# A change to a kernel

A Trainium2 kernel in raw Bass. Each change is traced through the code before it is run; then its result is given, and at the end why.

## The inputs

From the reference program:

~~~python
kernel_name = 'mk_cond_resid_d4_seqx_r2_c4d35f'
~~~

The reference program's inputs, by name, type and shape:

~~~text
x: float32 [16, 512, 512]
cond_1024: float32 [16, 512]
L0_cond_W1: float32 [512, 512]
L0_cond_b1: float32 [512]
L0_cond_W2: float32 [512, 512]
L0_cond_b2: float32 [512]
L1_cond_Wx: float32 [512, 512]
L1_cond_Wh: float32 [512, 512]
L1_cond_b: float32 [512]
L2_cond_W_f: float32 [512, 512]
L2_cond_b_f: float32 [512]
L2_cond_W_i: float32 [512, 512]
L2_cond_b_i: float32 [512]
L2_cond_W_h: float32 [512, 512]
L2_cond_b_h: float32 [512]
L3_cond_base_layer: float32 [512, 512]
L3_cond_w1: float32 [512, 512]
L3_cond_b1: float32 [512]
L3_cond_w2: float32 [512, 8192]
L3_cond_b2: float32 [8192]
L3_cond_ln_g: float32 [512]
L3_cond_ln_b: float32 [512]
~~~

## The kernel

This version passes the check below. Parts that the changes do not touch are left out, as marked.

~~~python
from contextlib import ExitStack
import concourse.bass as bass
from concourse import mybir
P = 128
B, T, D = 16, 512, 512
C = D // P
TS = 32
NBLK = T // TS
TOK = B * TS
RANK = 8
PADB = 32
EPS2 = 1e-8
# ... lines 13 to 16 left out
F32, F32R, F16, I32 = mybir.dt.float32, mybir.dt.float32r, mybir.dt.float16, mybir.dt.int32
ALU, ACT, AX = mybir.AluOpType, mybir.ActivationFunctionType, mybir.AxisListType
HEAD = 4
QUOTA = 6
# ... lines 21 to 23 left out
LAST_GROUPS = [("f", 0), ("i", 0), ("c", 0), ("f", 1), ("i", 1), ("c", 1), ("f", 2), ("i", 2), ("f", 3), ("i", 3), ("c", 2), ("c", 3)]
# ... lines 25 to 49 left out
def build(nc, x, cond, W1, b1, W2, b2, Wx, Wh, bx, Wf, bf, Wi, bi, Wc, bc, base, w1, c1, w2, c2, ln_g, ln_b, out):
    with ExitStack() as keep:
        def sb(name, shape, dt=F32):
            return keep.enter_context(nc.sbuf_tensor(name, shape, dt))
        ident = sb("ident", [P, P])
        condT = sb("condT", [P, C, PADB])
        x2_d, g_d, n_d = (nc.dram_tensor(s, [B, P, C, T], F32, kind="Internal").ap() for s in ("x2_d", "g_d", "n_d"))
        xa_d = nc.dram_tensor("xa_d", [RANK, B, D], F32, kind="Internal").ap()
        xb_d = nc.dram_tensor("xb_d", [B, 2 * RANK, D], F32, kind="Internal").ap()
        xnat = sb("xnat", [P, C, D])
        xnew = sb("xnew", [P, C, TOK])
        xt0 = sb("xt0", [P, C, TOK])
# ... lines 62 to 70 stand in the diff
    return steps[:].rearrange("p t c b -> p (t c b)").rearrange("p (c d) -> p c d", c=C)
def recurrence(nc, v):
# ... lines 73 to 78 stand in the diff
        def ps(name, shape):
            return ctx.enter_context(nc.psum_tensor(name, shape, F32))
        def sem(name):
# ... lines 82 to 94 stand in the diff
        with ExitStack() as early:
            stage = [early.enter_context(nc.sbuf_tensor(f"stage{e}", [P, C, D], F32)) for e in range(2)]
# ... lines 97 to 103 stand in the diff
        bank = [ps(f"bank{i}", [P, TOK]) for i in range(4)]
        trb = [ps(f"trb{i}", [P, TOK]) for i in range(2)]
        recb, aux = ps("recb", [P, TOK]), ps("aux", [P, TOK])
        rec = recb[:, 0:C * 2 * B].rearrange("p (c a b) -> p c a b", c=C, a=2)
        turned = recb[:, 2 * P:3 * P]
        lrp = [aux, bank[0], aux, bank[1]]
# ... lines 110 to 114 left out
        raw = {"1": by_chunk(hbuf), "2": by_chunk(xw[1]), "f": stage[0][:], "i": stage[1][:],
               "c": gates[:, 0:C]}
        wT1, wT2, wx, wh, w1h = xt[1][:], gn[:], xt[0][:], gates[:, 0:C], by_chunk(xw[1])
        ring = [flat(stage[0][:]), flat(stage[1][:]), flat(gates[:, 0:C])]
        c2s = gn
        lr = [rbuf[:, e, :].rearrange("p (r d) -> p r d", r=RANK) for e in range(2)]
        crow, cent, ae = sb("crow", [B, D]), sb("cent", [B, D]), sb("ae", [B, D])
        lng, lnb = sb("lng", [B, D]), sb("lnb", [B, D])
        row = sb("row", [1, 3, D])
# ... lines 124 to 127 left out
        hT, hgT = sb("hT", [P, C, PADB]), sb("hgT", [P, C, PADB])
        (d_cond, d_w1, d_w2, d_wx, d_wh, d_f, d_i, d_c, d_rows, d_ln, d_h1, d_bias, d_c2) = (
            sem("p_" + s) for s in "d_cond d_w1 d_w2 d_wx d_wh d_f d_i d_c d_rows d_ln d_h1 d_bias d_c2".split())
        d_ring, d_lr = [sem(f"p_d_ring{e}") for e in range(3)], [sem(f"p_d_lr{e}") for e in range(2)]
        (s_id, s_one, s_pad, s_cols, s_colsT, s_wt, s_w1T, s_w1Tv, s_w2T, s_w2Tv, s_z, s_zc, s_v, s_sg, s_turn, s_turned, s_ln, s_ae,
         s_mx, s_amx, s_wh, s_wxh, s_wxl, s_wt3, s_w3h, s_w3l, s_hyp, s_lr) = (
# ... lines 134 to 139 stand in the diff
        (s_tr, s_x1, s_x1h, s_x1l, s_mv, s_xp, s_xw, s_rec, s_pre0, s_pre, s_h, s_hs, s_x2, s_x2h, s_x2l, s_f, s_i, s_c, s_fs, s_is,
         s_gs, s_r, s_fr, s_in, s_g, s_n, s_h0) = (
            sem("r_" + s) for s in ("s_tr s_x1 s_x1h s_x1l s_mv s_xp s_xw s_rec s_pre0 s_pre s_h s_hs s_x2 s_x2h s_x2l s_f s_i s_c s_fs s_is "
                                    "s_gs s_r s_fr s_in s_g s_n s_h0").split())
        UP = C
        def cnt(j, per, pos):
            i, q = j
            return i * (2 * per) + (q * per + pos)
# ... lines 148 to 151 left out
        FIRST, LAST = (0, 0), (NBLK // 2 - 1, 1)
        def first(j, n=0):
# ... lines 154 to 156 left out
        def _(sp):
            def load_x(t0):
                for a in range(C):
                    sp.dma_start(xnat[:, a, :], x[a * P // TS:(a + 1) * P // TS, bass.ds(t0, TS), :]).then_inc(d_x, 16)
            def spill(dst, src, b, m, done):
                sp.dma_start(dst[:, :, m, bass.ds(b[0] * (2 * TS) + b[1] * TS, TS)].rearrange("b p t -> p b t"),
                             src.rearrange("p (b t) -> p b t", t=TS)).then_inc(done, 16)
# ... lines 164 to 167 left out
            def spill_gn(b, m):
                sp.wait_ge(s_g, cnt(b, C, UP + m + 1))
# ... lines 170 to 182 left out
            def weight(dst, src, done):
                sp.dma_start(dst, src.rearrange("(c p) d -> p c d", p=P)).then_inc(done, 16)
# ... lines 185 to 193 left out
            def factors_out(g):
                sp.wait_ge(s_lr, g + 1)
                for e in range(C):
                    src, d0 = lr[g % 2][e * PADB:e * PADB + B], (g % 2 * C + e) * (D // RANK)
# ... lines 198 to 219 left out
            sp.wait_ge(s_wh, 8)
# ... lines 221 to 224 left out
            for g in range(C):
                for e in range(C):
                    q = g * C + e
                    sp.dma_start(c2s[e * PADB:(e + 1) * PADB, g, :],
                                 as_row(v["c2"][q * D:(q + 1) * D]).to_broadcast([PADB, D])).then_inc(d_c2, 16)
# ... lines 230 to 236 left out
            load_x(3 * TS)
            factors_out(C - 1)
            spill_x2(FIRST)
            with sp.Fori(0, NBLK // 2 - 2) as i:
                for j, ahead in (((i, 1), 4), ((i + 1, 0), 5)):
                    middle(j, i * (2 * TS) + ahead * TS)
                    head(nxt(j))
            i = NBLK // 2 - 2
            middle((i, 1), 0)
            head((i + 1, 0))
            middle((i + 1, 0), None)
            head(LAST)
# ... lines 249 to 263 stand in the diff
                sp.wait_ge(s_n, cnt(LAST, C, UP + m + 1))
                spill(n_d, n_last[:, m, :], LAST, m, d_last)
            sp.wait_ge(d_x, 16 * C * (NBLK + 1))
            for e in range(2):
                sp.wait_ge(d_lr[e], 16 * C * 3)
            sp.wait_ge(d_bias, 64)
        @block.tensor
        def _(pe):
            def transpose(p, m, a):
                if m == 0 and a == 0:
                    pe.wait_ge(d_x, cnt(p, 16 * C, 16 * C))
                if a == 0 and (m >= 2 or not first(p)):
                    pe.wait_ge(s_x1, cnt(p, C, m - 1))
                done = nc.tensor.transpose(trb[m % 2][:, a * P:(a + 1) * P], xnat[:, a, m * P:(m + 1) * P], ident[:])
                if a == C - 1:
                    done.then_inc(s_tr, 1)
            def step(j, t):
                pe.wait_ge(s_hs, cnt(j, TS, t + 1))
# ... lines 282 to 289 left out
            def left_by_pass(n, b):
                kind, m = GROUPS[3 * C + n]
                pe.wait_ge({"f": s_fs, "i": s_is, "c": s_n}[kind], cnt(b, C, m + 1))
# ... lines 293 to 350 left out
            def first_block():
                at = 0
# ... lines 353 to 372 left out
            def steps(j, lo, hi, l2=True, prep=True):
                b = prv(j) if not first(j) else None
                for t in range(lo, hi):
# ... lines 376 to 378 left out
                    at, end = t * QUOTA, (t + 1) * QUOTA
# ... lines 380 to 485 left out
        def _(act):
# ... lines 487 to 514 left out
            def gate(b, kind, m, n=None):
                n = GROUPS.index((kind, m)) if n is None else n
                made, done, buf = (s_f, s_fs, fbuf) if kind == "f" else (s_i, s_is, ibuf)
# ... lines 518 to 520 left out
            def forget_share(b, m):
                act.wait_ge(s_fr, cnt(b, C, UP + m + 1))
                if first(b, NBLK - 1):
                    dst = g_last[:, m, :]
                else:
                    act.wait_ge(d_g[m % 2], cnt(b, 16 * C // 2, 16 * (m // 2) + 16))
                    dst = gst[:, m % 2, :]
# ... lines 528 to 577 left out
            for c in range(C):
                nc.scalar.copy(split["x"][0][:, c, :], wx[:, c, :]).then_inc(s_wxh, 1)
# ... lines 580 to 591 left out
            act.wait_ge(s_wh, 8)
            act.reg_load(unscale, whs[0:1, 3:4].bitcast(I32))
# ... lines 594 to 598 left out
            with act.Fori(0, NBLK // 2 - 1) as i:
                sigmoid_table()
                for j in ((i, 1), (i + 1, 0)):
                    steps(j, HEAD, TS)
                    steps(nxt(j), 0, HEAD)
            sigmoid_table()
            steps(LAST, HEAD, TS, prep=False)
# ... lines 606 to 625 stand in the diff
                pool.wait_ge(s_x1h, cnt(p, C, m + 1))
                nc.gpsimd.tensor_tensor(x1lo[:, m, :], xnew[:, m, :], x1hi[:, m, :].bitcast(F32), ALU.subtract).then_inc(s_x1l, 1)
            def x2_low(b, m):
                pool.wait_ge(s_x2h, cnt(b, C, m + 1))
                nc.gpsimd.tensor_tensor(x2lo[:, m, :], xt[b[1]][:, m, :], x2hi[:, m, :].bitcast(F32), ALU.subtract).then_inc(s_x2l, 1)
            def add_h(j, s):
                pool.wait_ge(s_h, cnt(j, 2 * TS, 2 * STAGE * (s + 1)))
                if s == 0:
                    pool.wait_ge(s_mv, cnt(j, C, C))
                xs = xt[j[1]][:].rearrange("p c (b t) -> p c b t", t=TS)[:, :, :, s * STAGE:(s + 1) * STAGE]
                nc.gpsimd.tensor_tensor(xs, xs, hbuf[:, s * STAGE:(s + 1) * STAGE].rearrange("p t c b -> p c b t"), ALU.add).then_inc(s_x2, 1)
            def shares(b, m):
                pool.wait_ge(s_r, cnt(b, C * PIECES, PIECES * (m + 1)))
                nc.gpsimd.tensor_tensor(ibuf[:, m % 2, :], ibuf[:, m % 2, :], rbuf[:, m % 2, :], ALU.mult).then_inc(s_in, 1)
                forget_part(b, m)
# ... lines 641 to 648 stand in the diff
                    shares(prv(b), C - 1)
                for m in range(C):
                    x2_low(b, m)
            def middle(j, l2=True, prep=True):
                p = nxt(nxt(j))
                b = prv(j) if not first(j) else None
# ... lines 655 to 658 left out
                if l2:
                    shares(b, 0)
                if prep:
                    x1_low(p, 1)
                if l2:
                    shares(b, 1)
# ... lines 665 to 672 left out
            nc.gpsimd.memset(ident[:], 0.0).then_inc(s_id, 1)
# ... lines 674 to 677 left out
            for c in range(C):
                pool.wait_ge(s_wxh, c + 1)
                nc.gpsimd.tensor_tensor(split["x"][1][:, c, :], wx[:, c, :], split["x"][0][:, c, :].bitcast(F32), ALU.subtract).then_inc(s_wxl, 1)
# ... lines 681 to 683 left out
            nc.gpsimd.partition_all_reduce(whs[:, 1:2], whs[:, 0:1], P, bass.bass_isa.ReduceOp.max).then_inc(s_amx, 1)
# ... lines 685 to 687 left out
            head((0, 1), l2=False)
            with pool.Fori(0, NBLK // 2 - 1) as i:
                for j in ((i, 1), (i + 1, 0)):
                    middle(j)
                    head(nxt(j))
            middle(LAST, prep=False)
# ... lines 694 to 704 stand in the diff
                dve.wait_ge(s_tr, cnt(p, C, m + 1))
                if not first(p):
                    dve.wait_ge(s_mv, cnt(prv(p), C, m + 1))
                    dve.wait_ge(s_x1l, cnt(prv(p), C, C if first(p, 1) else m + 1))
                nc.vector.tensor_tensor(xnew[:, m, :].rearrange("p (b t) -> p b t", t=TS), trb[m % 2][:].rearrange("p (b t) -> p b t", t=TS),
                                        gate2[:, m, :].unsqueeze(2).to_broadcast([P, B, TS]), ALU.mult).then_inc(s_x1, 1)
            def gate_sum(b, m):
                dve.wait_ge(s_fs, cnt(b, C, UP + m + 1))
                dve.wait_ge(s_is, cnt(b, C, UP + m + 1))
                dve.wait_ge(s_in, cnt(b, C, UP + m - 1))
                dve.wait_ge(s_fr, cnt(b, C, UP + m - 1))
                nc.vector.scalar_tensor_tensor(rbuf[:, m % 2, :], fbuf[:, m % 2, :], EPS2, ibuf[:, m % 2, :], ALU.add, ALU.add).then_inc(s_gs, 1)
# ... lines 717 to 721 left out
            def new_info(b, m, n=None):
                n = GROUPS.index(("c", m)) if n is None else n
                dve.wait_ge(s_c, cnt(b, C, UP + m + 1))
                dve.wait_ge(s_in, cnt(b, C, UP + m + 1))
                if first(b, NBLK - 1):
                    dst = n_last[:, m, :]
                else:
                    dve.wait_ge(d_n[m % 2], cnt(b, 16 * C // 2, 16 * (m // 2) + 16))
                    dst = nst[:, m % 2, :]
                nc.vector.scalar_tensor_tensor(dst, bank[n % 4][:], bias["c"][:, m:m + 1], ibuf[:, m % 2, :],
                                               ALU.add, ALU.mult).then_inc(s_n, 1)
# ... lines 733 to 749 left out
            def factors(g):
# ... lines 751 to 754 left out
                nc.vector.tensor_tensor(lr[g % 2], lrp[g][:].rearrange("p (d r) -> p r d", r=RANK),
                                        c2s[:, g, :].rearrange("p (d r) -> p r d", r=RANK), ALU.add).then_inc(s_lr, 1)
# ... lines 757 to 771 left out
            def steps(j, lo, hi, l2=True, prep=True, early=DVE_EARLY, late=DVE_LATE, work=work):
                for t in range(lo, hi):
                    if t == 0:
                        dve.wait_ge(s_xw, cnt(j, C, C))
                    dve.wait_ge(s_rec, cnt(j, TS, t + 1))
                    nc.vector.tensor_tensor(pre0[:], rec[:, :, 0, :], xw[j[1]][:, t], ALU.add).then_inc(s_pre0, 1)
                    dve.wait_ge(s_pre0, cnt(j, TS, t + 1))
                    nc.vector.tensor_tensor(pre[:], rec[:, :, 1, :], pre0[:], ALU.add).then_inc(s_pre, 1)
                    for item in early.get(t, []):
                        work(j, t, item, l2, prep)
                    dve.wait_ge(s_h, cnt(j, 2 * TS, 2 * t + 2))
# ... lines 783 to 788 stand in the diff
            for n, s in enumerate((s_c, s_fs, s_is, s_fr, s_in, s_g, s_n)):
                nc.vector.memset(pre0[:, 0, n:n + 1], 0.0).then_inc(s, UP)
            for n, s in enumerate(d_g + d_n):
                nc.vector.memset(pre0[:, 1, n:n + 1], 0.0).then_inc(s, 16)
            dve.wait_ge(d_cond, 16)
            nc.vector.tensor_reduce(stat[:, 0:1], crow[:], axis=AX.X, op=ALU.add).then_inc(s_ln, 1)
            dve.wait_ge(s_ln, 1)
            nc.vector.scalar_tensor_tensor(cent[:], stat[:, 0:1].to_broadcast([B, D]), -1.0 / D, crow[:], ALU.mult, ALU.add).then_inc(s_ln, 1)
            dve.wait_ge(s_cols, 1)
            dve.wait_ge(s_pad, 2)
            nc.vector.tensor_copy(condT[:, :, 0:B], cols).then_inc(s_colsT, 1)
            dve.wait_ge(s_ln, 3)
            nc.vector.tensor_scalar(stat[:, 2:3], stat[:, 1:2], 1.0 / D, LN_EPS, ALU.mult, ALU.add).then_inc(s_ln, 1)
# ... lines 802 to 807 left out
            nc.vector.tensor_tensor(hg[:], z, sg[:], ALU.mult).then_inc(s_v, 1)
# ... lines 809 to 815 left out
            nc.vector.scalar_tensor_tensor(cent[:], cent[:], stat[:, 0:1], lng[:], ALU.mult, ALU.mult).then_inc(s_ln, 1)
            dve.wait_ge(s_ln, 7)
            nc.vector.tensor_tensor(ae[:], cent[:], lnb[:], ALU.add).then_inc(s_ae, 1)
            dve.wait_ge(s_turn, 2)
            by_batch = turned.rearrange("p (c b) -> p c b", c=C)[:, :, 0:B]
            nc.vector.tensor_scalar(gate2[:], by_batch, 2.0, None, ALU.add).then_inc(s_turned, 1)
# ... lines 822 to 827 left out
            nc.vector.tensor_reduce(whs[:, 0:1], wh, axis=AX.XY, op=ALU.max, apply_absolute_value=True).then_inc(s_mx, 1)
            for m in range(2, C):
                dve.wait_ge(s_x1h, m + 1)
                nc.vector.tensor_tensor(x1lo[:, m, :], xnew[:, m, :], x1hi[:, m, :].bitcast(F32), ALU.subtract).then_inc(s_x1l, 1)
            dve.wait_ge(s_amx, 1)
            nc.vector.tensor_scalar(whs[:, 2:3].bitcast(I32), whs[:, 1:2].bitcast(I32), 0x7F800000, None, ALU.bitwise_and).then_inc(s_wh, 1)
            dve.wait_ge(s_wh, 1)
            nc.vector.tensor_scalar(whs[:, 0:1], whs[:, 2:3], 2.0 ** -100, 2.0 ** 120, ALU.max, ALU.min).then_inc(s_wh, 1)
            dve.wait_ge(s_wh, 2)
            nc.vector.tensor_scalar(whs[:, 3:4], whs[:, 0:1], 2.0 ** -14, None, ALU.mult).then_inc(s_wh, 1)
            nc.vector.tensor_scalar(whs[:, 1:2].bitcast(I32), whs[:, 0:1].bitcast(I32), -1, 254 << 23, ALU.mult, ALU.add).then_inc(s_wh, 1)
# ... lines 839 to 847 stand in the diff
            nc.vector.tensor_scalar(sbx[:], sbx[:], whs[:, 2:3], None, ALU.mult).then_inc(s_wh, 1)
            dve.wait_ge(s_turn, 3)
            nc.vector.tensor_scalar(h0wh[:], by_batch, whs[:, 2:3], None, ALU.mult).then_inc(s_turned, 1)
            dve.wait_ge(s_xw, C)
            dve.wait_ge(s_turned, 3)
            nc.vector.tensor_tensor(xw[0][:, 0], xw[0][:, 0], h0wh[:], ALU.add).then_inc(s_h0, 1)
            dve.wait_ge(s_h0, 1)
            steps(FIRST, 0, TS, early=DVE_FIRST_EARLY, late=DVE_FIRST_LATE, work=lambda j, t, item, l2, prep: first_work(item))
            steps((0, 1), 0, HEAD, early={}, late=DVE_SECOND_LATE, work=lambda j, t, item, l2, prep: first_work(item))
            with dve.Fori(0, NBLK // 2 - 1) as i:
                for j in ((i, 1), (i + 1, 0)):
                    steps(j, HEAD, TS)
                    steps(nxt(j), 0, HEAD)
            steps(LAST, HEAD, TS, prep=False)
            for m in range(C // 2, C):
                dve.wait_ge(s_x2h, cnt(LAST, C, m + 1))
                nc.vector.tensor_tensor(x2lo[:, m, :], xt[1][:, m, :], x2hi[:, m, :].bitcast(F32), ALU.subtract).then_inc(s_lowd, 1)
# ... lines 865 to 894 stand in the diff
            return ctx.enter_context(nc.sbuf_tensor(name, shape, dt))
        def ps(name, shape):
            return ctx.enter_context(nc.psum_tensor(name, shape, F32))
        def sem(name):
            return ctx.enter_context(nc.semaphore(name))
        NT = T // P
        PAIR = 2 * RANK
# ... lines 902 to 911 stand in the diff
        xa = sb("xa", [P, C, B, PAIR], F32R)
        xag = [sb(f"xag{q}", [P, C, 3 * GRP], F32R) for q in range(2)]
        xbr = [sb(f"xbr{q}", [YR, D]) for q in range(2)]
# ... lines 915 to 921 stand in the diff
        d_xa = sem("t_d_xa")
        d_g, d_n, d_x, d_xb = ([sem(f"t_d_{s}{q}") for q in range(2)] for s in ("g", "n", "x", "xb"))
        d_out = [sem(f"t_d_out{t}") for t in range(NT)]
        (s_zero, s_xat, s_xah, s_xal, s_xag, s_P, s_S, s_u, s_xp, s_H, s_x3, s_x3h, s_lowd, s_lowp, s_xbh, s_xbl,
         s_yp, s_yh, s_yl, s_op, s_o) = (
            sem("t_" + s) for s in ("s_zero s_xat s_xah s_xal s_xag s_P s_S s_u s_xp s_H s_x3 s_x3h s_lowd s_lowp s_xbh s_xbl "
                                    "s_yp s_yh s_yl s_op s_o").split())
        def cnt(b, per, pos):
            i, q = b
            return i * (2 * per) + (q * per + pos)
        def nxt(b):
            return (b[0], 1) if b[1] == 0 else (b[0] + 1, 0)
        def number(b):
            return b[0] * 2 + b[1]
# ... lines 936 to 939 left out
        def _(sp):
            streams = ((gin, g_d, d_g), (nin, n_d, d_n), (xin, x2_d, d_x))
            def load(q, b):
                for dst, src, done in streams:
                    sp.dma_start(dst[q], src[bass.ds(b, 1)].rearrange("a p c t -> (a p) c t")).then_inc(done[q], 16)
            def load_factor(q, b):
                for g in range(3):
                    sp.dma_start(grp(xbr[q], g), xb_d[bass.ds(b, 1), :, :].rearrange("a r d -> (a r) d")).then_inc(d_xb[q], 16)
            def load_ahead(b):
                sp.wait_ge(s_P, cnt(b, C, C))
                sp.wait_ge(s_S, cnt(b, C, C))
                sp.wait_ge(s_u, cnt(b, C, C))
                sp.wait_ge(s_xp, cnt(b, C, C))
# ... lines 953 to 955 left out
            def store(b):
                for t in range(NT):
                    sp.wait_ge(s_o, cnt(b, NT, NT + t + 1))
                    sp.dma_start(out[bass.ds(number(b), 1), t * P:(t + 1) * P, :].rearrange("a p d -> (a p) d"), oout[:, t, :]).then_inc(d_out[t], 16)
            sp.dma_start(xar[:], xa_d.rearrange("r b d -> (r b) d")).then_inc(d_xa, 16)
            sp.wait_ge(d_x2, 16 * C * NBLK)
            sp.dma_start(xin[1], x2_d[1]).then_inc(d_x[1], 16)
# ... lines 963 to 965 left out
            sp.wait_ge(d_last, 16 * 2 * C)
# ... lines 967 to 972 left out
            for q in range(2):
                store((B // 2 - 2, q))
            for q in range(2):
                store((B // 2 - 1, q))
            for t in range(NT):
# ... lines 978 to 997 stand in the diff
                nc.vector.tensor_tensor(X[b[1]][:, m, :], X[b[1]][:, m, :], U[b[1]][:, m, :], ALU.add).then_inc(s_x3, 1)
            def x3_low(b, m):
                dve.wait_ge(s_x3h, cnt(b, C, m + 1))
                nc.vector.tensor_tensor(x3lo[b[1]][:, m, :], X[b[1]][:, m, :], x3hi[b[1]][:, m, :].bitcast(F32), ALU.subtract).then_inc(s_lowd, 1)
            def factor_low(b):
                dve.wait_ge(s_xbh, cnt(b, 1, 1))
                nc.vector.tensor_tensor(grp(xbs[b[1]], 1), grp(xbr[b[1]], 1), grp(xbs[b[1]], 1).bitcast(F32), ALU.subtract).then_inc(s_xbl, 1)
            def y_low(b):
                dve.wait_ge(s_yh, cnt(b, 1, 1))
                nc.vector.tensor_tensor(grp(ys[b[1]], 2), grp(yp[b[1]], 2), grp(ys[b[1]], 2).bitcast(F32), ALU.subtract).then_inc(s_yl, 1)
            def body(b, ahead=True, behind=None):
                for m in range(C):
                    if ahead:
                        scans(nxt(b), m)
                    sum_u(b, m)
                    if m == 1 and behind:
                        y_low(behind)
                    if m == C - 1:
                        factor_low(b)
# ... lines 1017 to 1036 stand in the diff
                body((i, 1), True, (i, 0))
                body((i + 1, 0), True, (i, 1))
            body((B // 2 - 1, 1), False, (B // 2 - 1, 0))
            y_low((B // 2 - 1, 1))
        @block.gpsimd
        def _(pool):
            def times_n(b, m):
                q = b[1]
                if m == 0:
                    pool.wait_ge(d_n[q], b[0] * 16 + 16)
                pool.wait_ge(s_S, cnt(b, C, m + 1))
                nc.gpsimd.tensor_tensor(U[q][:, m, :], nin[q][:, m, :], Sb[:, m % 2, :], ALU.mult).then_inc(s_u, 1)
            def add_P(b, m):
                q = b[1]
                if m == 0:
                    pool.wait_ge(d_x[q], b[0] * 16 + 16)
                pool.wait_ge(s_P, cnt(b, C, m + 1))
                nc.gpsimd.tensor_tensor(X[q][:, m, :], xin[q][:, m, :], Pb[:, m % 2, :], ALU.add).then_inc(s_xp, 1)
            def x3_low(b, m):
                pool.wait_ge(s_x3h, cnt(b, C, m + 1))
                nc.gpsimd.tensor_tensor(x3lo[b[1]][:, m, :], X[b[1]][:, m, :], x3hi[b[1]][:, m, :].bitcast(F32), ALU.subtract).then_inc(s_lowp, 1)
            def body(b, ahead=True, before=None):
                if before:
                    pool.wait_ge(s_x3, cnt(before, C, C))
                    pool.wait_ge(s_lowd, cnt(before, LOW_BY_DVE, LOW_BY_DVE))
                for m in range(C):
                    if ahead:
                        times_n(nxt(b), m)
                        add_P(nxt(b), m)
                    if m >= LOW_BY_DVE:
# ... lines 1067 to 1074 stand in the diff
            for m in range(C):
                times_n((0, 1), m)
                add_P((0, 1), m)
            with pool.Fori(0, B // 2 - 1) as i:
                body((i, 1), True, (i, 0))
                body((i + 1, 0), True, (i, 1))
            body((B // 2 - 1, 1), False)
        @block.scalar
        def _(act):
            def free(b):
                act.wait_ge(s_op, cnt(b, NT, NT))
            def x3_high(b, m):
                act.wait_ge(s_x3, cnt(b, C, m + 1))
                nc.scalar.copy(x3hi[b[1]][:, m, :], X[b[1]][:, m, :]).then_inc(s_x3h, 1)
            def factor_high(b):
                act.wait_ge(d_xb[b[1]], b[0] * 48 + 48)
                nc.scalar.copy(xbs[b[1]][:], xbr[b[1]][:]).then_inc(s_xbh, 1)
            def factor_groups(b):
                nc.scalar.copy(xag[b[1]][:].rearrange("p c (g r) -> p c g r", r=GRP)[:, :, :, 0:PAIR],
                               xa[:, :, bass.ds(number(b), 1), :].to_broadcast([P, C, 3, PAIR])).then_inc(s_xag, 1)
            def y_high(b):
                act.wait_ge(s_yp, cnt(b, 1, 1))
                nc.scalar.copy(ys[b[1]][:], yp[b[1]][0:YR, :]).then_inc(s_yh, 1)
            def put_out(b, t):
                act.wait_ge(s_op, cnt(b, NT, 2 * NT + t + 1))
                act.wait_ge(d_out[t], number(b) * 16 + 16)
                nc.scalar.copy(oout[:, t, :], outp[t][:]).then_inc(s_o, 1)
            def body(b, behind=None):
                free(b)
                factor_groups(b)
                factor_high(b)
                for m in range(C):
                    x3_high(b, m)
                    if m == 0 and behind:
                        y_high(behind)
                    for t in ({2: (0,), 3: (1, 2, 3)}.get(m, ()) if behind else ()):
                        put_out(behind, t)
            act.wait_ge(s_xat, 1)
            nc.scalar.copy(xa[:, :, :, 0:RANK], xat[:].rearrange("p c r b -> p c b r")).then_inc(s_xah, 1)
            act.wait_ge(s_yl, 2)
            act.wait_ge(s_xal, 1)
            body((0, 0))
            with act.Fori(0, B // 2 - 1) as i:
                body((i, 1), (i, 0))
                body((i + 1, 0), (i, 1))
            body((B // 2 - 1, 1), (B // 2 - 1, 0))
            y_high((B // 2 - 1, 1))
            for t in range(NT):
                put_out((B // 2 - 1, 1), t)
        @block.tensor
        def _(pe):
            def product(b, t):
                q = b[1]
                pe.wait_ge(s_o, cnt(b, NT, t + 1))
                tok = slice(t * P, (t + 1) * P)
                for m in range(C):
                    for e, (a, w) in enumerate(((x3hi[q], bhi), (x3lo[q], bhi), (x3hi[q], blo))):
                        nc.tensor.matmul(outp[t][:], a[:, m, tok], w[:, m, :], start=(m == 0 and e == 0), stop=False)
            def low_rank(b, t):
                q = b[1]
                nc.tensor.matmul(outp[t][:], ys[q][:, t * P:(t + 1) * P], xbs[q][:], start=False, stop=True).then_inc(s_op, 1)
# ... lines 1136 to 1139 left out
            with pe.Fori(0, B // 2) as i:
                for q in range(2):
# ... lines 1142 to 1144 left out
                    pe.wait_ge(s_lowd, cnt(b, LOW_BY_DVE, LOW_BY_DVE))
                    pe.wait_ge(s_lowp, cnt(b, C - LOW_BY_DVE, C - LOW_BY_DVE))
# ... lines 1147 to 1179 left out
~~~

## The check

Each version is built for the chip and then run in the instruction-level simulator with its race detector on. The run must end, and the outputs must be finite and agree with the reference within bounds. A version can fail by a data race, a semaphore race, a deadlock, NaN or inf, wrong values, a read of memory that it has not written, or a refusal by the build. The simulator fills memory that was never written with NaN and refuses most reads of bytes that still belong to an earlier tile.

## Change 1, to the kernel above

~~~diff
--- before.py
+++ after.py
@@ -62,9 +62,13 @@
         xw = [sb(f"xw{q}", [P, TS, C, B]) for q in range(2)]
         hbuf = sb("hbuf", [P, TS, C, B])
         wx_hi, wx_lo = sb("wx_hi", [P, C, D], F32R), sb("wx_lo", [P, C, D], F32R)
+        U0, X0 = sb("U0", [P, C, T]), sb("X0", [P, C, T])
+        Sb, Pb = sb("Sb", [P, 2, T]), sb("Pb", [P, 2, T])
+        const = sb("const", [P, 2])
         gin, nin, xin, braw = [xnew[:], by_chunk(xw[0])], [by_chunk(hbuf), by_chunk(xw[1])], [xt0[:], xnat[:]], xnat[:]
         bhi, blo = wx_hi, wx_lo
         d_x2, d_last = (keep.enter_context(nc.semaphore(s)) for s in ("d_x2", "d_last"))
+        one, zero = (const[:, e:e + 1].to_broadcast([P, T]) for e in range(2))
         recurrence(nc, locals())
         tail(nc, locals())
 def by_chunk(steps):
@@ -73,6 +77,7 @@
     x, ident, condT = v["x"], v["ident"], v["condT"]
     x2_d, g_d, n_d, xa_d, xb_d = (v[k] for k in "x2_d g_d n_d xa_d xb_d".split())
     xnat, xnew, xw, hbuf, gin, nin, xin, braw, bhi, blo = (v[k] for k in "xnat xnew xw hbuf gin nin xin braw bhi blo".split())
+    U0, X0, Sb, Pb, const, one, zero = (v[k] for k in "U0 X0 Sb Pb const one zero".split())
     with ExitStack() as ctx:
         def sb(name, shape, dt=F32):
             return ctx.enter_context(nc.sbuf_tensor(name, shape, dt))
@@ -82,13 +87,13 @@
             return ctx.enter_context(nc.semaphore(name))
         split = {k: (sb(f"{k}_hi", [P, C, D], F32R), sb(f"{k}_lo", [P, C, D], F32R)) for k in "fic"}
         split["x"] = v["wx_hi"], v["wx_lo"]
-        wh_hi, wh_lo = sb("wh_hi", [P, C, D], F16), sb("wh_lo", [P, C, D], F16)
+        wh_hi, wh_lo = (b[:].bitcast(F16).rearrange("p e (f d) -> p (e f) d", d=D) for b in (Sb, Pb))
         whs = sb("whs", [P, 4])
         sbx = sb("sbx", [P, C])
         bias = {k: sb(f"bias_{k}", [P, C]) for k in "fic"}
         h0wh = sb("h0wh", [P, C, B])
         gate2 = sb("gate2", [P, C, B])
-        xt = [v["xt0"], sb("xt1", [P, C, TOK])]
+        xt = [v["xt0"], U0]
         with ExitStack() as late:
             g_last, n_last = (late.enter_context(nc.sbuf_tensor(s, [P, C, TOK], F32)) for s in ("g_last", "n_last"))
         x1hi, x1lo = sb("x1hi", [P, C, TOK], F32R), sb("x1lo", [P, C, TOK], F32R)
@@ -97,7 +102,7 @@
         x2hi, x2lo = sb("x2hi", [P, C, TOK], F32R), sb("x2lo", [P, C, TOK], F32R)
         hs = sb("hs", [P, C, 2, B], F16)
         pre0, pre = sb("pre0", [P, C, B]), sb("pre", [P, C, B])
-        gates, gn = sb("gates", [P, 6, TOK]), sb("gn", [P, 4, TOK])
+        gates, gn = sb("gates", [P, 6, TOK]), X0
         fbuf, ibuf, rbuf = gates[:, 0:2], gates[:, 2:4], gates[:, 4:6]
         gst, nst = gn[:, 0:2], gn[:, 2:4]
         warm = sb("warm", [P, 1])
@@ -134,6 +139,8 @@
             sem("p_" + s) for s in ("s_id s_one s_pad s_cols s_colsT s_wt s_w1T s_w1Tv s_w2T s_w2Tv s_z s_zc s_v s_sg s_turn s_turned s_ln s_ae "
                                     "s_mx s_amx s_wh s_wxh s_wxl s_wt3 s_w3h s_w3l s_hyp s_lr").split())
         d_x2, d_last = v["d_x2"], v["d_last"]
+        d_early0 = [sem(f"r_d_early{n}") for n in range(3)]
+        s_gc, s_nc, s_xc, s_bS, s_bP, s_bu, s_bx, s_bH = (sem("r_" + s) for s in "s_gc s_nc s_xc s_bS s_bP s_bu s_bx s_bH".split())
         d_x, d_early, d_base = (sem("r_" + s) for s in "d_x d_early d_base".split())
         s_b2, s_bh, s_lowd = (sem("r_" + s) for s in "s_b2 s_bh s_lowd".split())
         d_g, d_n = ([sem(f"r_d_{s}{e}") for e in range(2)] for s in "gn")
@@ -249,15 +256,17 @@
             middle(LAST, None)
             sp.wait_ge(d_x2, 16 * C * (NBLK - 1))
             spill_x2(LAST)
-            weight(braw, v["base"], d_base)
             for m in range(2, C):
                 spill_gn(prv(LAST), m)
             for e in range(2):
                 sp.wait_ge(d_g[e], 16 * (C // 2 * (NBLK - 1) + 1))
                 sp.wait_ge(d_n[e], 16 * (C // 2 * (NBLK - 1) + 1))
             early = T - TS
-            for b, dst, src in ((0, gin, g_d), (0, nin, n_d), (0, xin, x2_d), (1, gin, g_d), (1, nin, n_d)):
-                sp.dma_start(dst[b][:, :, 0:early], src[b, :, :, 0:early]).then_inc(d_early, 16)
+            for n, (dst, src) in enumerate(((gin, g_d), (nin, n_d), (xin, x2_d))):
+                sp.dma_start(dst[0][:, :, 0:early], src[0, :, :, 0:early]).then_inc(d_early0[n], 16)
+            weight(braw, v["base"], d_base)
+            for dst, src in ((gin, g_d), (nin, n_d)):
+                sp.dma_start(dst[1][:, :, 0:early], src[1, :, :, 0:early]).then_inc(d_early, 16)
             for m in range(C):
                 sp.wait_ge(s_g, cnt(LAST, C, UP + m + 1))
                 spill(g_d, g_last[:, m, :], LAST, m, d_last)
@@ -606,20 +615,27 @@
             for m in range(C):
                 x2_high(LAST, m)
             forget_share(prv(LAST), C - 1)
+            def last_cols(m):
+                act.wait_ge(s_g, UP + C * (NBLK - 1) + m + 1)
+                for b in range(2):
+                    done = nc.scalar.copy(gin[b][:, m, T - TS:], g_last[:, m, b * TS:(b + 1) * TS])
+                done.then_inc(s_gc, 1)
             for kind, m in LAST_GROUPS[:-2]:
                 if kind != "c":
                     gate(LAST, kind, m, LAST_GROUPS.index((kind, m)))
                 if kind == "i" and m:
                     forget_share(LAST, m - 1)
-                if (kind, m) == ("c", 0):
+                if (kind, m) == ("i", 2):
+                    act.wait_ge(d_early0[0], 16)
+                    act.wait_ge(d_early, 32)
+                    last_cols(0)
+                    last_cols(1)
                     for c in range(C):
                         act.wait_ge(s_b2, c + 1)
                         nc.scalar.copy(bhi[:, c, :], braw[:, c, :]).then_inc(s_bh, 1)
+            last_cols(2)
             forget_share(LAST, C - 1)
-            act.wait_ge(d_early, 80)
-            act.wait_ge(s_g, UP + C * NBLK)
-            for b in range(2):
-                nc.scalar.copy(gin[b][:, :, T - TS:], g_last[:, :, b * TS:(b + 1) * TS])
+            last_cols(3)
         @block.gpsimd
         def _(pool):
             def x1_low(p, m):
@@ -641,8 +657,6 @@
             def forget_part(b, m):
                 pool.wait_ge(s_r, cnt(b, C * PIECES, PIECES * (m + 1)))
                 nc.gpsimd.tensor_tensor(fbuf[:, m % 2, :], fbuf[:, m % 2, :], rbuf[:, m % 2, :], ALU.mult).then_inc(s_fr, 1)
-            def first_end(dst, src, b):
-                nc.gpsimd.tensor_copy(dst[:, :, T - TS:], src[:, :, b * TS:(b + 1) * TS])
             def head(j, l2=True):
                 b = prv(j)
                 if l2:
@@ -694,11 +708,31 @@
             for m in range(C // 2):
                 x2_low(LAST, m)
             shares(prv(LAST), C - 1)
-            for m in range(C - 1):
-                shares(LAST, m)
-            pool.wait_ge(d_early, 80)
-            first_end(xin[0], xt[1], 0)
+            def first_u(m):
+                if m == 0:
+                    pool.wait_ge(d_x2, 16 * C * NBLK)
+                    pool.wait_ge(s_x2h, C * NBLK)
+                    pool.wait_ge(s_lowd, C // 2)
+                    pool.wait_ge(s_xc, 1)
+                pool.wait_ge(s_nc, m + 1)
+                pool.wait_ge(s_bS, m + 1)
+                nc.gpsimd.tensor_tensor(U0[:, m, :], nin[0][:, m, :], Sb[:, m % 2, :], ALU.mult).then_inc(s_bu, 1)
+            def first_x(m):
+                pool.wait_ge(s_xc, 1)
+                pool.wait_ge(s_bP, m + 1)
+                nc.gpsimd.tensor_tensor(X0[:, m, :], xin[0][:, m, :], Pb[:, m % 2, :], ALU.add).then_inc(s_bx, 1)
+            shares(LAST, 0)
+            shares(LAST, 1)
+            pool.wait_ge(d_early0[2], 16)
+            nc.gpsimd.tensor_copy(xin[0][:, :, T - TS:], xt[1][:, :, 0:TS]).then_inc(s_xc, 1)
+            shares(LAST, 2)
+            for m in range(2):
+                first_u(m)
+                first_x(m)
             forget_part(LAST, C - 1)
+            for m in range(2, C):
+                first_u(m)
+                first_x(m)
         @block.vector
         def _(dve):
             def x1_gated(p, m):
@@ -783,6 +817,8 @@
                     nc.vector.tensor_tensor(hs[:, :, 1, :], hbuf[:, t], hs[:, :, 0, :], ALU.subtract).then_inc(s_hs, 1)
                     for item in late.get(t, []):
                         work(j, t, item, l2, prep)
+            nc.vector.memset(const[:, 0:1], 1.0)
+            nc.vector.memset(const[:, 1:2], 0.0)
             nc.vector.memset(condT[:], 0.0).then_inc(s_pad, 1)
             nc.vector.memset(aeT[:], 0.0).then_inc(s_pad, 1)
             nc.vector.memset(hs[:], 0.0).then_inc(s_hs, 1)
@@ -839,9 +875,9 @@
             dve.wait_ge(s_wh, 4)
             nc.vector.tensor_scalar(whs[:, 2:3], whs[:, 1:2], 2.0 ** 14, None, ALU.mult).then_inc(s_wh, 1)
             dve.wait_ge(s_wh, 5)
-            nc.vector.tensor_scalar(wh_hi[:], wh, whs[:, 2:3], None, ALU.mult).then_inc(s_wh, 1)
+            nc.vector.tensor_scalar(wh_hi, wh, whs[:, 2:3], None, ALU.mult).then_inc(s_wh, 1)
             dve.wait_ge(s_wh, 6)
-            nc.vector.scalar_tensor_tensor(wh_lo[:], wh, whs[:, 2:3], wh_hi[:], ALU.mult, ALU.subtract).then_inc(s_wh, 1)
+            nc.vector.scalar_tensor_tensor(wh_lo, wh, whs[:, 2:3], wh_hi, ALU.mult, ALU.subtract).then_inc(s_wh, 1)
             dve.wait_ge(s_z, 3)
             nc.vector.tensor_copy(zs[:], z).then_inc(s_zc, 1)
             dve.wait_ge(d_bias, 16)
@@ -865,30 +901,61 @@
             for t in range(HEAD):
                 for item in DVE_EARLY.get(t, []) + DVE_LATE.get(t, []):
                     work(nxt(LAST), t, item, True, False)
-            dve.wait_ge(d_base, 16)
-            for c in range(C):
-                at = slice(c * P, (c + 1) * P)
-                nc.vector.scalar_tensor_tensor(braw[:, c, at], ident[:], 2.0, braw[:, c, at], ALU.mult, ALU.add).then_inc(s_b2, 1)
+            def last_cols(m):
+                if m == 0:
+                    dve.wait_ge(d_early0[1], 16)
+                    dve.wait_ge(d_early, 32)
+                dve.wait_ge(s_n, UP + C * (NBLK - 1) + m + 1)
+                for b in range(2):
+                    done = nc.vector.tensor_copy(nin[b][:, m, T - TS:], n_last[:, m, b * TS:(b + 1) * TS])
+                done.then_inc(s_nc, 1)
+            def first_scans(m):
+                dve.wait_ge(s_gc, m + 1)
+                if m >= 2:
+                    dve.wait_ge(s_bu, m - 1)
+                nc.vector.tensor_tensor_scan(Sb[:, m % 2, ::-1], gin[0][:, m, ::-1], zero, 1.0, ALU.mult, ALU.add).then_inc(s_bS, 1)
+                if m >= 2:
+                    dve.wait_ge(s_bx, m - 1)
+                nc.vector.tensor_tensor_scan(Pb[:, m % 2, :], gin[0][:, m, :], zero, condT[:, m, 0:1], ALU.mult, ALU.add).then_inc(s_bP, 1)
+            def first_sum(m):
+                dve.wait_ge(s_bu, m + 1)
+                nc.vector.tensor_tensor_scan(U0[:, m, :], one, U0[:, m, :], 0.0, ALU.mult, ALU.add).then_inc(s_bH, 1)
+                dve.wait_ge(s_bx, m + 1)
+                dve.wait_ge(s_bH, m + 1)
+                nc.vector.tensor_tensor(X0[:, m, :], X0[:, m, :], U0[:, m, :], ALU.add)
             for m in range(C):
                 gate_sum(LAST, m)
                 recip(LAST, m, 0, PIECES)
-                if m == 0:
-                    for c in range(C):
-                        dve.wait_ge(s_bh, c + 1)
-                        nc.vector.tensor_tensor(blo[:, c, :], braw[:, c, :], bhi[:, c, :].bitcast(F32), ALU.subtract)
                 if m < 2:
                     new_info(LAST, m, LAST_GROUPS.index(("c", m)))
-            new_info(LAST, C - 2, LAST_GROUPS.index(("c", C - 2)))
+                if m == 1:
+                    dve.wait_ge(d_base, 16)
+                    for c in range(C):
+                        at = slice(c * P, (c + 1) * P)
+                        nc.vector.scalar_tensor_tensor(braw[:, c, at], ident[:], 2.0, braw[:, c, at], ALU.mult, ALU.add).then_inc(s_b2, 1)
+                if m == 2:
+                    last_cols(0)
+                    last_cols(1)
+                    first_scans(0)
+                    first_scans(1)
+            new_info(LAST, 2, LAST_GROUPS.index(("c", 2)))
             dve.wait_ge(s_r, C * PIECES * NBLK)
             nc.vector.tensor_tensor(ibuf[:, 1, :], ibuf[:, 1, :], rbuf[:, 1, :], ALU.mult).then_inc(s_in, 1)
-            new_info(LAST, C - 1, LAST_GROUPS.index(("c", C - 1)))
-            dve.wait_ge(d_early, 80)
-            dve.wait_ge(s_n, UP + C * NBLK)
-            for b in range(2):
-                nc.vector.tensor_copy(nin[b][:, :, T - TS:], n_last[:, :, b * TS:(b + 1) * TS])
+            new_info(LAST, 3, LAST_GROUPS.index(("c", 3)))
+            last_cols(2)
+            last_cols(3)
+            first_scans(2)
+            first_sum(0)
+            first_sum(1)
+            first_scans(3)
+            dve.wait_ge(s_bh, C)
+            first_sum(2)
+            first_sum(3)
+            for c in range(C):
+                nc.vector.tensor_tensor(blo[:, c, :], braw[:, c, :], bhi[:, c, :].bitcast(F32), ALU.subtract)
 def tail(nc, v):
     condT, out, ident = v["condT"], v["out"], v["ident"]
-    gin, nin, xin, bhi, blo = (v[k] for k in "gin nin xin bhi blo".split())
+    gin, nin, xin, bhi, blo, U0, X0, Sb, Pb, one, zero = (v[k] for k in "gin nin xin bhi blo U0 X0 Sb Pb one zero".split())
     x2_d, g_d, n_d, xa_d, xb_d, d_x2, d_last = (v[k] for k in "x2_d g_d n_d xa_d xb_d d_x2 d_last".split())
     with ExitStack() as ctx:
         def sb(name, shape, dt=F32):
@@ -902,10 +969,8 @@
         GRP = 32
         YR = 2 * GRP + PAIR
         LOW_BY_DVE = 2
-        one, zero = sb("one", [P, T]), sb("zero", [P, T])
-        Sb, Pb = sb("Sb", [P, 2, T]), sb("Pb", [P, 2, T])
-        U = [sb(f"U{q}", [P, C, T]) for q in range(2)]
-        X = [sb(f"X{q}", [P, C, T]) for q in range(2)]
+        U = [U0, sb("U1", [P, C, T])]
+        X = [X0, sb("X1", [P, C, T])]
         x3hi = [sb(f"x3hi{q}", [P, C, T], F32R) for q in range(2)]
         x3lo = [sb(f"x3lo{q}", [P, C, T], F32R) for q in range(2)]
         xar = sb("xar", [P, D])
@@ -915,7 +980,7 @@
         xbs = [sb(f"xbs{q}", [YR, D], F32R) for q in range(2)]
         ys = [sb(f"ys{q}", [YR, T], F32R) for q in range(2)]
         oout = sb("oout", [P, NT, D])
-        start = sb("start", [P, NT + 5])
+        start = sb("start", [P, 32])
         yp = [ps(f"yp{q}", [P, T]) for q in range(2)]
         outp = [ps(f"outp{i}", [P, D]) for i in range(NT)]
         xat = ps("xat", [P, C, RANK, B])
@@ -978,20 +1043,18 @@
                 sp.wait_ge(d_out[t], 16 * (B + 1))
         @block.vector
         def _(dve):
-            def scans(b, m, first=False):
+            def scans(b, m):
                 q = b[1]
-                if m == 0 and not first:
+                if m == 0:
                     dve.wait_ge(d_g[q], b[0] * 16 + 16)
-                if m >= 2 or not first:
-                    dve.wait_ge(s_u, cnt(b, C, m - 1))
-                nc.vector.tensor_tensor_scan(Sb[:, m % 2, ::-1], gin[q][:, m, ::-1], zero[:], 1.0, ALU.mult, ALU.add).then_inc(s_S, 1)
-                if m >= 2 or not first:
-                    dve.wait_ge(s_xp, cnt(b, C, m - 1))
-                nc.vector.tensor_tensor_scan(Pb[:, m % 2, :], gin[q][:, m, :], zero[:], condT[:, m, bass.ds(number(b), 1)],
+                dve.wait_ge(s_u, cnt(b, C, m - 1))
+                nc.vector.tensor_tensor_scan(Sb[:, m % 2, ::-1], gin[q][:, m, ::-1], zero, 1.0, ALU.mult, ALU.add).then_inc(s_S, 1)
+                dve.wait_ge(s_xp, cnt(b, C, m - 1))
+                nc.vector.tensor_tensor_scan(Pb[:, m % 2, :], gin[q][:, m, :], zero, condT[:, m, bass.ds(number(b), 1)],
                                              ALU.mult, ALU.add).then_inc(s_P, 1)
             def sum_u(b, m):
                 dve.wait_ge(s_u, cnt(b, C, m + 1))
-                nc.vector.tensor_tensor_scan(U[b[1]][:, m, :], one[:], U[b[1]][:, m, :], 0.0, ALU.mult, ALU.add).then_inc(s_H, 1)
+                nc.vector.tensor_tensor_scan(U[b[1]][:, m, :], one, U[b[1]][:, m, :], 0.0, ALU.mult, ALU.add).then_inc(s_H, 1)
             def add_sum(b, m):
                 dve.wait_ge(s_xp, cnt(b, C, m + 1))
                 dve.wait_ge(s_H, cnt(b, C, m + 1))
@@ -1017,20 +1080,15 @@
                     add_sum(b, m)
                     if 0 < m <= LOW_BY_DVE:
                         x3_low(b, m - 1)
-            nc.vector.memset(one[:], 1.0).then_inc(s_o, NT)
-            nc.vector.memset(zero[:], 0.0).then_inc(s_op, 2 * NT)
-            for n, s in enumerate(d_out + d_g + d_n + d_x[:1]):
-                nc.vector.memset(start[:, n:n + 1], 0.0).then_inc(s, 16)
-            dve.wait_ge(s_op, 2 * NT)
-            for m in range(C):
-                scans((0, 0), m, True)
-                dve.wait_ge(s_P, m + 1)
-                dve.wait_ge(d_x[0], 16)
-                nc.vector.tensor_tensor(X[0][:, m, :], xin[0][:, m, :], Pb[:, m % 2, :], ALU.add).then_inc(s_xp, 1)
+            ups = [(s, 16) for s in d_out + d_g + d_n + d_x[:1]] + [(s, C) for s in (s_S, s_P, s_u, s_xp, s_H, s_x3)] + [(s_o, NT), (s_op, 2 * NT)]
+            for n, (s, up) in enumerate(ups):
+                nc.vector.memset(start[:, n:n + 1], 0.0).then_inc(s, up)
+            for m in range(LOW_BY_DVE):
+                x3_low((0, 0), m)
             dve.wait_ge(s_xah, 1)
             nc.vector.tensor_tensor(xa[:, :, :, RANK:PAIR], xat[:].rearrange("p c r b -> p c b r"),
                                     xa[:, :, :, 0:RANK].bitcast(F32), ALU.subtract).then_inc(s_xal, 1)
-            body((0, 0), False)
+            factor_low((0, 0))
             for m in range(C):
                 scans((0, 1), m)
             with dve.Fori(0, B // 2 - 1) as i:
@@ -1067,8 +1125,6 @@
                         x3_low(b, m)
             for q in range(2):
                 nc.gpsimd.memset(xbr[q][:], 0.0).then_inc(s_zero, 1)
-            for m in range(C):
-                times_n((0, 0), m)
             nc.gpsimd.memset(xag[0][:].bitcast(F32), 0.0).then_inc(s_yl, 1)
             nc.gpsimd.memset(xag[1][:].bitcast(F32), 0.0).then_inc(s_yl, 1)
             body((0, 0), False)
~~~

### Trace

1. Diff, in order.
- Keep level: U0, X0, Sb, Pb, const are allocated; `one`/`zero` become broadcasts of const.
- Recurrence: wh_hi/wh_lo become F16 views of Sb/Pb; xt[1] becomes U0; gn becomes X0.
- Semaphores: d_early0[3], s_gc, s_nc, s_xc, s_bS, s_bP, s_bu, s_bx, s_bH are added.
- SP: three early loads on d_early0, then base, then two loads on d_early (32).
- ACT: per-chunk `last_cols`; bhi moves to ("i", 2).
- Pool: xin[0] tail copy, `first_u`, `first_x`.
- DVE: const memsets; `last_cols`, `first_scans`, `first_sum`; braw at m == 1, blo last.
- Tail: U[0], X[0], Sb, Pb come from keep; `start` grows; startup raises s_S, s_P, s_u, s_xp, s_H, s_x3 by C; then `x3_low` twice, the s_xal subtract and `factor_low` replace the first scans and `body((0, 0), False)`.

2. Shapes of the views. Sb is [128, 2, 512] F32, 4096 bytes; as F16 it is [2, 1024], and `(f d)` with d=512 gives [P, 4, 512], the old shape. X0, U0 are [P, 4, 512], the same as gn and xt1. These fit.

3. Does `first_scans(0)` overwrite Sb while the PE still reads wh_hi? DVE ran `steps(LAST, HEAD, TS, prep=False)`, whose `dve.wait_ge(s_rec, cnt(j, TS, t + 1))` at t=31 follows the last recurrence product. Closed for every printed use.

4. Does `first_x` overwrite gst/nst during a spill? SP waits `d_g[e]` and `d_n[e]` at 16*(2*15+1)=496 before the early loads. Pool waits d_early0[2], and s_xc follows that. Closed. For U0 over xt[1], `first_u(0)` waits d_x2 at 16*4*16=1024, s_x2h at 64, s_lowd at 2 and s_xc.

5. const has memsets without an increment. Later DVE instructions, such as the hs memset, raise semaphores and thousands of instructions pass before the scans read it; waits on DVE's own later completions lie between. Scalar operands and SBUF scans are legal VectorE work.

6. Can the recurrence end lock? ACT at ("i", 2) needs s_g for m=0,1, hence pool `shares(LAST, 0)` and `(1)`, hence DVE recip 0 and 1, which precede. Its bhi copies need s_b2, made by DVE at m == 1. DVE at m == 2 needs f2 and i2 gates, both before the ACT stop, then s_gc 1 and 2.
Pool does shares 0, 1, 2, then `first_u(0)` with s_nc 1 and s_bS 1 from DVE at m == 2. `forget_part(LAST, 3)` follows pool's m=0,1 work, which needs s_bS and s_bP only up to 2. DVE's `first_scans(2)` needs s_gc 3 (forget share 2), s_bu 1, s_bx 1. `first_scans(3)` needs s_gc 4, so s_fr from that forget_part, which is reachable. `first_u(3)` needs s_bS 4, issued before `first_sum(3)`. No cycle here.

7. Semaphores with two raisers: s_in gets three from pool and the fourth from DVE, after `new_info(LAST, 2, ...)` waited for the third. Ordered. In `first_sum`, the U0 scan waits s_bu and the add waits s_bx and s_bH.

8. Tail memory against the g_last/n_last spills still in flight. With a stack layout and little padding, g_last starts near 49152+592=49744 after keep and n_last ends near 66128. Tail xar lies near 49152, xag near 55296, xbr near 58368 to 62464. Pool's `nc.gpsimd.memset(xbr[q][:], 0.0)` has no printed wait on d_last, and SP waits d_last only inside the tail. The question is whether a spill can still be reading. The last n_last spill is issued after s_n of m=3, and DVE then performs several 512-element scans and sums before the block ends. A possible race, dependent on allocation and on how the block end treats DMA; it stays open. In the passing layout xar also crossed n_last, but on the same SP queue, so it does not settle the memset.

9. Tail startup counts. ups put 4 on s_S, s_P, s_u, s_xp, s_H, s_x3. `scans((0, 1), 0)` waits s_u at cnt=4-1=3, met; pool's `times_n((0, 1), 0)` waits s_S at 5, met after DVE's first scan. `x3_high((0,0), m)` waits s_x3 at m+1, met by 4. s_o gets 4 and s_op 8, as the removed memsets gave. s_x3h is not in ups.

10. Tail startup order on DVE and ACT. DVE after ups:
`for m in range(LOW_BY_DVE): x3_low((0, 0), m)`, whose first line is `dve.wait_ge(s_x3h, cnt(b, C, m + 1))`, so it waits for s_x3h ≥ 1. Only later come `dve.wait_ge(s_xah, 1)` and the subtract with `.then_inc(s_xal, 1)`.
Who raises s_x3h? Only ACT's `x3_high`, called from `body`. ACT's printed start is: `act.wait_ge(s_xat, 1)`, the xah copy, `act.wait_ge(s_yl, 2)`, `act.wait_ge(s_xal, 1)`, then `body((0, 0))`. So s_x3h stays 0 until s_xal is 1.
Who raises s_xal? The only printed increment is the DVE subtract that stands behind `x3_low`. The wait is stated per instruction stream: DVE's stream cannot pass its own `wait_ge`, nor ACT's its own. DVE waits for ACT's s_x3h, ACT waits for DVE's s_xal.

11. Does another line break the cycle? The old order had the xal subtract before `body((0, 0), False)`, which held the `x3_low` calls; the diff moves `x3_low` ahead. Pool's `x3_low` raises s_lowp only. The Trainium skill's overview says engines have their own instruction streams and meet only through semaphores, so nothing else frees either. The cycle holds on every schedule.

12. Weighing: the recurrence half is consistent, with the spill overlap of step 8 only possible. The tail lock of step 10 is certain. The forecast is that the run stops early in the tail, DVE at s_x3h and ACT at s_xal.

Verdict before the run: it deadlocks (chance of passing: 3 in 100).

### Result

The version failed with a data race.

~~~text
RaceCondition: Single-core race (core 0)
WRITE(xbr0) without proper synchronization with prior op READ(n_last) that updates d_last to 32, but this WRITE only waited on d_last >= 0. The prior op is SDMA packets on HWDGE queue of SP (qSPDynamicHW) engines 0,1,2,3,4,5,6,7,8,9,10,11,12,13,14,15 (#333 on engine 0).
Prior Instruction I-430 :  SP DMACopy wait:S[r_s_n]>=65 out=[dt.float32@n_d_set+480:[[2048, 128], [262144, 16], [1, 32]]] in=[dt.float32@n_last_set:[[2048, 128], [32, 16], [1, 32]]] queue=qSPDynamicHW mode=Copy oob_is_err=True cce_op=AluOpType.bypass single_packet=False ant_dge_precooked=True  update:S[d_last]+=16
Current Instruction I-9640 :  PL Memset out=[dt.float32@xbr0_set:[[512, 80], [1, 512]]] mode=Const constant=0  update:S[t_s_zero]++1
~~~

## Trying a fix

Step 8 found it: I-9640, Pool's `xbr0` memset, waited on `d_last >= 0`; I-430, the m=0 `n_last` spill (`s_n>=65`), brings `d_last` to 32. Pool must wait for all eight spills, 128, also covering `xag`. Raising `s_xal` before `x3_low` would remove step 10's lock.

~~~diff
--- before.py
+++ after.py
@@ -1084,9 +1084,9 @@
             for n, (s, up) in enumerate(ups):
                 nc.vector.memset(start[:, n:n + 1], 0.0).then_inc(s, up)
-            for m in range(LOW_BY_DVE):
-                x3_low((0, 0), m)
             dve.wait_ge(s_xah, 1)
             nc.vector.tensor_tensor(xa[:, :, :, RANK:PAIR], xat[:].rearrange("p c r b -> p c b r"),
                                     xa[:, :, :, 0:RANK].bitcast(F32), ALU.subtract).then_inc(s_xal, 1)
+            for m in range(LOW_BY_DVE):
+                x3_low((0, 0), m)
             factor_low((0, 0))
             for m in range(C):
@@ -1124,4 +1124,5 @@
                     if m >= LOW_BY_DVE:
                         x3_low(b, m)
+            pool.wait_ge(d_last, 16 * 2 * C)
             for q in range(2):
                 nc.gpsimd.memset(xbr[q][:], 0.0).then_inc(s_zero, 1)
~~~

The count 128 is reached by spills that SP issues before the tail, so Pool cannot lock there, and its later `xag` memsets are covered. Raising `s_xal` first lets ACT reach `x3_high`. The `xar` write relies on ring order and `xa` on `d_xa`, as in the passing layout. What remains is the left-out SP lines: the factor load likely waits for `s_zero`, which would also order `xbs`. A pass is likely. Chance of passing: 84 in 100.

The patched version passed the check.

The run confirms that the patched version passes; it was not run on a chip. The patch cures the race: Pool's first tail writes now follow every `g_last` and `n_last` spill. It gives up Pool's overlap with them, and places `x3_low` for m = 0 and 1 behind the `s_xal` subtract. A wait at the end of SP's recurrence would serve only if the end of that block holds Pool back until SP has finished, which no printed line shows. No run tested the second move alone. The forecast's `s_zero` wait was a guess at left-out lines.

## Why change 1 failed

A semaphore shows that a DMA has finished only once its full increment has arrived: that is the rule of the Trainium skill's DMA page, and Pool's memsets had no such wait.

Counted from the end of the kept buffers, without padding, `n_last` ended at byte 82512 before the change and `xbr0` began at 87040, so layout alone protected the unchanged memset. The change lowered the two by 16384 and 28672 bytes. A chip could be harmed too: a late spill would store zeros in `n_d`.

For the lock, the rule is that an increment must not stand behind a wait that needs that increment on another engine's stream.

The trace in hindsight. Step 8 reached the right pair, quoted the memset and its missing wait, then left it open. It reasoned from the m = 3 spill, but that slice of `n_last` lies at 64080 to 66128, past both `xbr` buffers (58368 to 62464); m = 0, 1 and 2 overlap them. Time spent in DVE scans was allowed to weigh although it orders nothing. The printed sizes and the absence of a `d_last` wait before the tail, on Pool or on any other engine, decide it once the block end does not wait for the spills, as the report shows it did not.

Step 12 then ranked this as "only possible" and put the tail lock first. The race detector refuses an unordered pair when the second access comes, and the memset is Pool's first printed tail instruction.

The lock of steps 10 and 11 follows from the code, but no run showed it: the race ended the first run, and the patched version has the `s_xal` subtract ahead of `x3_low`.

To carry over. When a change moves buffers between stacked allocation scopes, recompute which old buffers each later scope's first writes cover, and show that each such write comes after every DMA that may still be reading them. A wait for the full increment does this, on the writing stream or on one that hands over to it by a semaphore; for a write by a later DMA, so does ring order, where the two meet in one ring.
